# A change to a kernel

A Trainium2 kernel in raw Bass. Each change is traced through the code before it is run; then its result is given, and at the end why.

## The inputs

The reference program's inputs, by name, type and shape:

~~~text
x: float32 [6250, 128]
src: int32 [106250]
dst: int32 [106250]
edge_weight: float32 [106250]
L0_gnn_W1: float32 [257, 128]
L0_gnn_b1: float32 [128]
L0_gnn_W2: float32 [128, 128]
L0_gnn_b2: float32 [128]
L0_gnn_U1: float32 [256, 128]
L0_gnn_c1: float32 [128]
L0_gnn_U2: float32 [128, 128]
L0_gnn_c2: float32 [128]
L1_gnn_factors: float32 [6250, 128]
L1_gnn_Wm: float32 [256, 128]
L1_gnn_bm: float32 [128]
L1_gnn_Wc: float32 [256, 128]
L1_gnn_bc: float32 [128]
L2_gnn_W: float32 [4, 128, 32]
L2_gnn_a_l: float32 [4, 32]
L2_gnn_a_r: float32 [4, 32]
L3_gnn_W_in: float32 [2, 128, 128]
L3_gnn_W_out: float32 [2, 128, 128]
~~~

## The kernel

This version passes the check below. Parts that the changes do not touch are left out, as marked.

~~~python
from contextlib import ExitStack
import concourse.bass as bass
from concourse import mybir
P = 128
E = 106250
N = 6250
F = 128
HEADS = 4
HID = F // HEADS
EB = 512
CT = EB // P
NB = -(-E // EB)
NB += -NB % CT
EP = NB * EB
T = EP // P
TC = -(-T // P)
TL = T - (TC - 1) * P
NG = -(-N // EB)
NT = NG * CT
NP = NT * P
SLOTS = 4
STRETCH = 8
assert NB % (2 * STRETCH) == 0 and STRETCH * CT * 4 == P
# ... lines 24 to 31 left out
def steps(eng, n, unroll, *pieces):
    last = max(lag for lag, _ in pieces)
    head = -(-(last + unroll) // unroll) * unroll
    main = max(head, n - n % unroll)
    def alone(i):
        for lag, f in pieces:
            if 0 <= i - lag < n:
                f((i - lag) // unroll, (i - lag) % unroll)
    for i in range(min(head, n + last)):
        alone(i)
    if main > head:
        with eng.Fori(head // unroll, main // unroll) as r:
            for u in range(unroll):
                for lag, f in pieces:
                    d = u - lag
                    f(r + d // unroll if d // unroll else r, d % unroll)
    for i in range(main, n + last):
        alone(i)
def gnn_program(nc, a, out):
# ... lines 51 to 55 left out
    def sem(name):
        return ctx.enter_context(nc.semaphore(name))
    def dram(name, shape, dt=F32):
        return nc.dram_tensor(name, shape, dt, kind="Internal").ap()
    with ctx:
        meta_d = dram("edge_meta", [4, EP], BF16)
        weight_d = dram("edge_weight_padded", [1, EP])
        dst_d = dram("dst_rows", [T, P])
        last_dst_d = dram("tile_last_dst", [1, T])
# ... lines 65 to 75 left out
        x_nm = sb("x_nm", [P, NT, F])
        xT = sb("xT", [P, NP])
        src_cols = sb("src_cols", [P, T], I32)
        rank_cols = sb("rank_cols", [P, T])
        first_dst = sb("first_dst", [P, TC], I32)
        start_i = sb("start_i", [P, NT], I32)
        end_i = sb("end_i", [P, NT], I32)
        mask = sb("mask", [P, NT])
        inv_deg = sb("inv_deg", [P, NT])
# ... lines 85 to 107 left out
        NS = NB // STRETCH
        over_head = sb("over_head", [P, RT * P])
        tile_of = sb("tile_of", [P, RT]); head_of = sb("head_of", [P, HEADS]); head_ofT = sb("head_ofT", [HEADS, P])
        bar_c = sb("bar_c", [P, NS, P], BF16); first_c = sb("first_c", [P, NS, P], BF16); last_bar = sb("last_bar", [HEADS, T], BF16)
# ... lines 112 to 125 left out
        v_done = sem("v_done")
# ... lines 127 to 179 left out
        def part(q, s, unroll, n):
            lo = q * (unroll * n) + s * n
            return slice(lo, lo + n) if isinstance(q, int) else bass.ds(lo, n)
        with ExitStack() as pctx:
# ... lines 184 to 191 left out
                used[where] += words
                t = t if dt == F32 else t.bitcast(dt)
                return t.rearrange("p (a b) -> p a b", b=shape[1]) if len(shape) > 1 else t
            dst_r, src_r = carve("x", [TC, P], I32), carve("x", [TC, P], I32)
            prev_r = psb("prev_r", [P, TC], I32)
            prev_f = psb("prev_f", [P, TC])
            goes, bar, rank_b, first_b = (carve("x", [TC, P], BF16) for _ in range(4))
            begins = carve("x", [TC, P])
            dst_f, src_f, rank_f = carve("gath", [TC, P]), carve("gath", [TC, P]), carve("gath", [TC, P])
            zeros = carve("gath", [EP * F // P // (2 * NG)])
            lasts, junk = carve("gath", [T]), (carve("gath", [T]), small[:, :, :].rearrange("p a b -> p (a b)")[:, 0:T])
            node_i = psb("node_i", [P, NT], I32)
            node_f = psb("node_f", [P, NT])
            tail = psb("tail", [1, P])
            tiles = psb("tiles", [P, NT])
            tiles_i = psb("tiles_i", [P, NT], I32)
            inside = psb("inside", [P, NT])
            start_f = psb("start_f", [P, NT])
            end_f = psb("end_f", [P, NT])
            lone = psb("lone", [P, NT])
            start_t = psb("start_t", [NT, P])
            end_t = psb("end_t", [NT, P])
            found = xT[:, :].rearrange("p (t k) -> p t k", k=P)
            def psem(name):
                return pctx.enter_context(nc.semaphore(name))
            filled = psem("prep_filled"); zeroed = psem("prep_zeroed"); zero_ready = psem("prep_zero_ready")
            loaded = psem("prep_loaded"); ident_done = sem("ident_done")
            marked = psem("prep_marked"); written = psem("prep_written"); turned = psem("prep_turned")
            rows_f_ready = psem("prep_rows_f_ready"); p_done = psem("p_done"); turn_free = psem("prep_turn_free")
            dst_written = psem("prep_dst_written"); lasts_in = psem("prep_lasts_in"); tiles_ready = psem("prep_tiles_ready")
            found_in = sem("prep_found_in"); start_ready = psem("prep_start_ready"); start_out = psem("prep_start_out")
            start_written = psem("prep_start_written"); end_in = sem("prep_end_in"); back_ready = psem("prep_back_ready")
            weights_in = psem("weights_in"); heads_ready = psem("prep_heads_ready"); dst_ready = psem("prep_dst_ready"); scores_ready = psem("prep_scores_ready")
            wm_in = psem("wm_in"); fac_in = [psem(f"fac_in{s}") for s in range(SLOTS)]
            fac_last = same[0]; fac_last_ready = psem("fac_last_ready")
            fac_turned = psem("fac_turned"); fac_tab = psem("fac_tab")
            facT = psem("facT"); fac_bank_free = psem("fac_bank_free")
            fac_stored = [psem(f"fac_stored{s}") for s in range(2)]
            full = (TC - 1) * P
            rest = E // P - full
            left = E % P
            with nc.Block() as block:
                @block.sync
                def _(sp):
                    sp.wait_ge(filled, 3)
                    sp.sem_inc(filled, -3)
                    for r, t in ((dst_r, a["dst"]), (src_r, a["src"])):
                        sp.dma_start(r[:, 0:TC - 1, :], t[0:full * P].rearrange("(c p k) -> p c k", p=P, k=P)).then_inc(loaded, 16)
                        sp.dma_start(r[0:rest, TC - 1, :], t[full * P:(full + rest) * P].rearrange("(p k) -> p k", k=P)).then_inc(loaded, 16)
                        sp.dma_start(r[rest:rest + 1, TC - 1, 0:left], t[E - left:E].rearrange("(p k) -> p k", p=1)).then_inc(loaded, 16)
                    with nc.allow_non_contiguous_dma("one word of each tile"):
                        for c in range(TC):
                            lo, n = (1, P - 1) if c == 0 else (0, P if c < TC - 1 else rest + 1)
                            first = (c * P + lo - 1) * P
                            sp.dma_start(prev_r[lo:lo + n, c:c + 1],
# ... lines 247 to 266 left out
                    for c in range(TC):
                        n = P if c < TC - 1 else TL
                        sp.dma_start(dst_d[c * P:c * P + n, :], dst_f[0:n, c, :]).then_inc(dst_written, 16)
# ... lines 270 to 274 left out
                    sp.dma_start(lasts[:, :], last_dst_d[0, :].partition_broadcast(P)).then_inc(lasts_in, 16)
# ... lines 276 to 310 left out
                def _(act):
# ... lines 312 to 316 left out
                    def fill(q, s):
# ... lines 318 to 320 left out
                        for j in range(2):
                            lo = q * (2 * SLOTS) + (2 * s + j)
                            z_at = z[:, lo:lo + 1, :] if isinstance(q, int) else z[:, bass.ds(lo, 1), :]
                            act.dma_start(z_at, zeros.unsqueeze(1)).then_inc(zeroed, 16)
                    def load(q, s):
# ... lines 326 to 335 left out
                    def store(q, s):
# ... lines 337 to 346 left out
                    steps(act, NG, SLOTS, (0, load), (0, fill), (3, keep_turned), (4, store))
# ... lines 348 to 350 left out
                        act.wait_ge(fac_stored[s], 16)
                        act.sem_inc(fac_stored[s], -16)
                    act.wait_ge(fac_bank_free, 1)
                    act.sem_inc(fac_bank_free, -1)
                @block.gpsimd
                def _(pool):
                    pool.memset(dst_r[:, TC - 1, :], N).then_inc(filled, 1)
                    pool.memset(src_r[:, TC - 1, :], 0).then_inc(filled, 1)
                    pool.memset(prev_r[:, 1:TC], N).then_inc(p_done, 1)
                    pool.memset(prev_r[:, 0:1], -1).then_inc(p_done, 1)
                    pool.memset(ident[:, :], 0.0).then_inc(p_done, 1)
                    pool.memset(eps[:, :], LN_EPS).then_inc(p_done, 1)
                    pool.memset(over_head[:, :], 0.0).then_inc(p_done, 1)
                    pool.memset(tail[:, :], float(EP)).then_inc(p_done, 1)
                    pool.iota(node_i[:, :], pattern=[[P, NT]], base=0, channel_multiplier=1).then_inc(p_done, 1)
                    pool.wait_ge(p_done, 7)
                    pool.sem_inc(p_done, -7)
                    pool.sem_inc(filled, 1)
                    pool.affine_select(out=ident[:, :], in_=ident[:, :], compare_op=ALU.not_equal, fill=1.0, base=0,
                                       pattern=[[-1, P]], channel_multiplier=1).then_inc(ident_done, 1)
                    pool.affine_select(out=over_head[:, :], in_=over_head[:, :], compare_op=ALU.not_equal, fill=1.0, base=0,
                                       pattern=[[-1, RT * HEADS], [0, HID]], channel_multiplier=1).then_inc(ident_done, 1)
                    last_row = pool.to_reg(T - 1)
                    pool.wait_ge(tiles_ready, 1)
                    pool.sem_inc(tiles_ready, -1)
                    for t in range(NT):
                        pool.indirect_dma_start(out=found[:, t, :], out_offset=None, in_=dst_d[:, :],
                                                in_offset=bass.IndirectOffsetOnAxis(ap=tiles_i[:, t:t + 1], axis=0),
                                                bounds_check=last_row, oob_is_err=False).then_inc(found_in, 16)
                @block.vector
                def _(v):
                    def chain(ins):
                        ins.then_inc(v_done, 1)
                        v.wait_ge(v_done, 1)
                        v.sem_inc(v_done, -1)
                    chain(v.memset(zeros[:, :], 0.0))
                    v.sem_inc(zero_ready, 1)
                    chain(v.memset(fac_last[:, :, :], 0.0))
                    v.sem_inc(fac_last_ready, 1)
                    chain(v.memset(x_nm[:, N // P:NT, :], 0.0))
                    v.sem_inc(n_load_ready, 1)
                    for s in range(2):
                        chain(v.memset(scan[s][:, :], 0.0))
                    chain(v.memset(zero_c[:, :], 0.0))
                    chain(v.memset(max_carry[:, :], 0.0))
                    chain(v.memset(sum_carry[:, :], 0.0))
                    v.wait_ge(loaded, 16 * (6 + TC))
                    v.sem_inc(loaded, -16 * (6 + TC))
                    v.tensor_copy(dst_f[:, :, :], dst_r[:, :, :]).then_inc(v_done, 1)
                    v.tensor_copy(prev_f[:, :], prev_r[:, :]).then_inc(v_done, 1)
                    v.tensor_copy(first_dst[:, :], dst_r[:, :, 0]).then_inc(v_done, 1)
                    v.tensor_copy(node_f[:, :], node_i[:, :]).then_inc(v_done, 1)
# ... lines 403 to 409 left out
                    chain(v.tensor_scalar(bar[:, :, :], goes[:, :, :], -1.0, BIG, ALU.add, ALU.mult))
                    chain(v.tensor_scalar(begins[:, :, :], goes[:, :, :], -1.0, 1.0, ALU.mult, ALU.add))
                    chain(v.memset(begins[:, :, 0:1], 0.0))
                    for c in range(TC):
                        v.tensor_tensor_scan(rank_f[:, c, :], begins[:, c, :], begins[:, c, :], 0.0, ALU.add, ALU.max).then_inc(v_done, 1)
# ... lines 415 to 419 left out
                    chain(v.tensor_scalar(first_b[:, :, :], begins[:, :, :], -1.0, BIG, ALU.add, ALU.mult))
                    v.sem_inc(marked, 1)
                    chain(v.tensor_copy(src_f[:, :, :], src_r[:, :, :]))
                    v.sem_inc(rows_f_ready, 1)
                    for c in range(TC):
                        n = P if c < TC - 1 else TL
                        v.wait_ge(turned, 1)
                        v.sem_inc(turned, -1)
                        v.tensor_copy(src_cols[:, c * P:c * P + n], bank[c % 2][:, 0:n])
                        v.tensor_copy(rank_cols[:, c * P:c * P + n], bank[c % 2][:, P:P + n]).then_inc(turn_free, 1)
                    v.wait_ge(ident_done, 2)
                    ones_at = over_head[:, :].rearrange("p (t h d) -> p t h d", h=HEADS, d=HID)[:, :, :, 0]
                    chain(v.reduce_sum(tile_of[:, :], ones_at, mybir.AxisListType.X))
                    chain(v.reduce_sum(head_of[:, :], ones_at.rearrange("p t h -> p h t"), mybir.AxisListType.X))
                    v.sem_inc(heads_ready, 1)
                    v.wait_ge(turned, 1)
                    v.sem_inc(turned, -1)
                    chain(v.tensor_copy(head_ofT[:, :], bank[4][0:HEADS, 0:P]))
                    v.wait_ge(weights_in, 16 * 18)
                    for m, w in enumerate((al, ar)):
                        by_head = w[:, :].rearrange("p (h d) -> p h d", h=HEADS)
                        chain(v.tensor_tensor(by_head, by_head, wh[:, :, :], ALU.mult))
                        chain(v.reduce_sum(w_score[:, m, :], by_head, mybir.AxisListType.X))
                    v.sem_inc(scores_ready, 1)
                    v.wait_ge(lasts_in, 16)
                    v.sem_inc(lasts_in, -16)
                    v.sem_inc(v_done, 1)
                    with v.Fori(0, NT // 2) as q:
                        for u in range(2):
                            v.wait_ge(v_done, 1)
                            v.sem_inc(v_done, -1)
                            v.tensor_scalar(junk[u][:, :], lasts[:, :], node_f[:, bass.ds(q * 2 + u, 1)], None, ALU.is_lt, ALU.add,
                                            accum_out=tiles[:, bass.ds(q * 2 + u, 1)]).then_inc(v_done, 1)
                    v.wait_ge(v_done, 1)
                    v.sem_inc(v_done, -1)
                    chain(v.tensor_scalar(tiles[:, :], tiles[:, :], float(T - 1), None, ALU.min))
                    chain(v.tensor_copy(tiles_i[:, :], tiles[:, :]))
                    v.sem_inc(tiles_ready, 1)
                    v.wait_ge(found_in, 16 * NT)
                    v.sem_inc(v_done, 1)
                    with v.Fori(0, NT // 2) as q:
                        for u in range(2):
                            v.wait_ge(v_done, 1)
                            v.sem_inc(v_done, -1)
                            v.tensor_scalar(junk[u][:, 0:P], found[:, bass.ds(q * 2 + u, 1), :], node_f[:, bass.ds(q * 2 + u, 1)], None, ALU.is_lt, ALU.add,
                                            accum_out=inside[:, bass.ds(q * 2 + u, 1)]).then_inc(v_done, 1)
                    v.wait_ge(v_done, 1)
                    v.sem_inc(v_done, -1)
                    chain(v.scalar_tensor_tensor(start_f[:, :], tiles[:, :], float(P), inside[:, :], ALU.mult, ALU.add))
                    v.sem_inc(start_ready, 1)
                    v.wait_ge(turned, 1)
                    v.sem_inc(turned, -1)
                    chain(v.tensor_copy(start_t[:, :], bank[2][0:NT, 0:P]))
                    v.sem_inc(start_out, 1)
                    v.wait_ge(turned, 1)
                    v.sem_inc(turned, -1)
                    chain(v.tensor_copy(end_f[:, :], bank[3][:, 0:NT]))
                    chain(v.tensor_tensor(lone[:, :], end_f[:, :], start_f[:, :], ALU.subtract))
                    chain(v.tensor_scalar(mask[:, :], lone[:, :], 1.0, None, ALU.min))
                    chain(v.tensor_scalar(inv_deg[:, :], lone[:, :], 1.0, None, ALU.max))
                    chain(v.reciprocal(inv_deg[:, :], inv_deg[:, :]))
                    chain(v.tensor_tensor(inv_deg[:, :], inv_deg[:, :], mask[:, :], ALU.mult))
                    chain(v.tensor_scalar(end_f[:, :], end_f[:, :], -1.0, 0.0, ALU.add, ALU.max))
                    chain(v.tensor_copy(end_i[:, :], end_f[:, :]))
                    chain(v.tensor_scalar(lone[:, :], mask[:, :], -FAR, FAR, ALU.mult, ALU.add))
                    chain(v.tensor_tensor(lone[:, :], lone[:, :], start_f[:, :], ALU.add))
                    chain(v.tensor_copy(start_i[:, :], lone[:, :]))
                    for at in (start_i, end_i):
                        v.tensor_scalar(node_i[:, :], at[:, :], P - 1, 2, ALU.bitwise_and, ALU.logical_shift_left).then_inc(v_done, 1)
                        v.tensor_scalar(tiles_i[:, :], at[:, :], 7, CT - 1, ALU.logical_shift_right, ALU.bitwise_and).then_inc(v_done, 1)
                        v.wait_ge(v_done, 2)
                        v.sem_inc(v_done, -2)
                        chain(v.tensor_tensor(node_i[:, :], node_i[:, :], tiles_i[:, :], ALU.bitwise_or))
# ... lines 493 to 495 left out
                def _(pe):
# ... lines 497 to 525 left out
                    steps(pe, NG, SLOTS, (0, turn), (1, product))
                    pe.wait_ge(start_ready, 1)
                    pe.sem_inc(start_ready, -1)
                    pe.transpose(bank[2][0:NT, 0:P], start_f[:, :], ident[:, :]).then_inc(turned, 1)
                    pe.wait_ge(end_in, 16)
                    pe.sem_inc(end_in, -16)
                    pe.transpose(bank[3][:, 0:NT], end_t[:, :], ident[0:NT, 0:NT]).then_inc(turned, 1)
# ... lines 533 to 555 left out
        def node_phase(k):
# ... lines 557 to 577 left out
            with nc.Block() as block:
                @block.gpsimd
                def _(pool):
                    last_row = pool.to_reg(EP - 1)
                    def gather(q, s):
# ... lines 583 to 587 left out
                        for c in range(CT):
                            pool.indirect_dma_start(out=gath[s][:, c, 0:width], out_offset=None, in_=from_d[:, :],
                                                    in_offset=bass.IndirectOffsetOnAxis(ap=idx[s][:, c:c + 1], axis=0),
                                                    bounds_check=last_row, oob_is_err=False).then_inc(node_got[s], 16)
                    def scatter(q, s):
# ... lines 593 to 597 left out
                        for c in range(CT):
                            pool.indirect_dma_start(out=first_d[:, :],
                                                    out_offset=bass.IndirectOffsetOnAxis(ap=scatter_idx[s][:, c:c + 1], axis=0),
                                                    in_=recv_o[s][:, c, :], in_offset=None,
                                                    bounds_check=last_row, oob_is_err=False).then_inc(scattered[s], 16)
                    work = [(8 if gathers else 0, scatter)] * makes_recv + [(0, gather)] * gathers
                    if work:
                        steps(pool, NG, 2, *work)
                @block.sync
                def _(sp):
# ... lines 608 to 618 left out
                    if work:
                        steps(sp, NG, 2, *work)
# ... lines 621 to 628 left out
                def _(v):
                    def chain(ins, n=1):
                        ins.then_inc(v_done, 1)
                        v.wait_ge(v_done, n)
                        v.sem_inc(v_done, -n)
                    def tiled(t):
                        return t[:, :].rearrange("p (t f) -> p t f", f=F)
                    def aggregate(q, s):
# ... lines 637 to 642 left out
                        if k == 1:
                            chain(v.tensor_tensor(o, g, b2[:, :].unsqueeze(1).to_broadcast([P, CT, F]), ALU.add))
                            chain(v.tensor_tensor(o, o, tile_mask.to_broadcast([P, CT, F]), ALU.mult))
                        elif k == 3:
                            h = head_sum[:, :].rearrange("p (t h) -> p t h", h=HEADS)
                            chain(v.tensor_scalar(h, gath[s][:, :, F:F + HEADS], 1e-16, None, ALU.add))
# ... lines 649 to 663 left out
                    def update(q, s):
# ... lines 665 to 676 left out
                        if k == 1:
                            chain(v.tensor_tensor(y, r, c2[:, :].unsqueeze(1).to_broadcast([P, CT, F]), ALU.add))
                            chain(v.tensor_tensor(y, x, y, ALU.add))
                        elif k == 2:
                            chain(v.tensor_tensor(y, x, r, ALU.add))
                            chain(v.tensor_tensor(y, x, y, ALU.add))
                        elif k == 3:
                            chain(v.tensor_tensor(y, x, agg[s][:, :, :], ALU.add))
# ... lines 685 to 687 left out
                        else:
                            chain(v.tensor_tensor(y, x, r, ALU.add))
# ... lines 690 to 747 left out
                    steps(v, NG, 2, *work)
# ... lines 749 to 757 left out
                def _(act):
                    def chain(ins):
                        ins.then_inc(a_done, 1)
                        act.wait_ge(a_done, 1)
                        act.sem_inc(a_done, -1)
# ... lines 763 to 801 left out
                    steps(act, NG, 2, *work)
# ... lines 803 to 807 left out
                def _(pe):
# ... lines 809 to 849 left out
                    steps(pe, NG, 2, *work)
# ... lines 851 to 854 left out
        def edge_phase(k):
# ... lines 856 to 862 left out
            rounds = NB // SLOTS
            with nc.Block() as block:
                @block.gpsimd
                def _(pool):
                    last_row = pool.to_reg(NP - 1)
                    if expands:
                        for c in range(TC):
                            pool.indirect_dma_start(out=firsts[c // CT][:, c % CT, :], out_offset=None, in_=recv_d[:, :],
                                                    in_offset=bass.IndirectOffsetOnAxis(ap=first_dst[:, c:c + 1], axis=0),
                                                    bounds_check=last_row, oob_is_err=False).then_inc(firsts_got, 16)
                    def gather(q, s):
# ... lines 874 to 880 left out
                        for c in range(CT):
                            pool.indirect_dma_start(out=landed[s][:, c, 0:width], out_offset=None, in_=table[:, :],
                                                    in_offset=bass.IndirectOffsetOnAxis(ap=idx[s][:, c:c + 1], axis=0),
                                                    bounds_check=last_row, oob_is_err=False).then_inc(gathered[s], 16)
                    if k != 2:
                        steps(pool, NB, SLOTS, (0, gather))
# ... lines 887 to 891 left out
                def _(sp):
# ... lines 893 to 902 left out
                    def load(q, s):
                        sp.wait_ge(e_meta_free, 1)
                        sp.sem_inc(e_meta_free, -1)
                        lo, hi = marks
                        sp.dma_start(meta[s][:, lo:hi, :], meta_d[lo:hi, part(q, s, SLOTS, EB)].partition_broadcast(P)).then_inc(meta_in[s], 16)
# ... lines 908 to 920 left out
                    def store(q, s):
# ... lines 922 to 924 left out
                    steps(sp, NB, SLOTS, (0, load), *[(3, keep_factor)] * (k == 1), (5, store))
                @block.tensor
                def _(pe):
# ... lines 928 to 959 left out
                    def turn_back(q, s):
# ... lines 961 to 967 left out
                    steps(pe, NB, SLOTS, (0, senders), *[(1, message)] * (k == 1), (3 if expands else 2, turn_back))
                @block.scalar
                def _(act):
                    def chain(ins):
                        ins.then_inc(a_done, 1)
                        act.wait_ge(a_done, 1)
                        act.sem_inc(a_done, -1)
                    def indices(q, s):
# ... lines 976 to 987 left out
                    def keep_rows(q, s):
# ... lines 989 to 1002 left out
                    ahead = [(0, indices)] * (k != 2)
                    steps(act, NB, SLOTS, (4, first), *ahead, (7 if expands else 5, keep_rows))
# ... lines 1005 to 1008 left out
                def _(v):
# ... lines 1010 to 1013 left out
                    def chain(ins):
                        ins.then_inc(v_done, 1)
                        v.wait_ge(v_done, 1)
                        v.sem_inc(v_done, -1)
                    def same_receiver(q, s):
# ... lines 1019 to 1024 left out
                    def reduce(q, s):
# ... lines 1026 to 1039 left out
                        chain(v.tensor_tensor_scan(scan[s % 2][:, :], go_on, src, scan[1 - s % 2][:, EB - 1:EB],
                                                   ALU.add if k == 1 else ALU.mult, ALU.max if k == 1 else ALU.add))
# ... lines 1042 to 1044 left out
                    if expands:
                        steps(v, NB, SLOTS, (0, same_receiver), (2, reduce))
                    else:
                        steps(v, NB, SLOTS, (0, reduce))
            started["edge"] += k != 2
        def attention_phase():
            U, SB = 2 * STRETCH, STRETCH
# ... lines 1052 to 1054 left out
            with nc.Block() as block:
                @block.gpsimd
                def _(pool):
                    last_row = pool.to_reg(NP - 1)
                    for c in range(TC):
                        pool.indirect_dma_start(out=firsts[c // CT][:, c % CT, :], out_offset=None, in_=recv_d[:, :],
                                                in_offset=bass.IndirectOffsetOnAxis(ap=first_dst[:, c:c + 1], axis=0),
                                                bounds_check=last_row, oob_is_err=False).then_inc(firsts_got, 16)
                    def gather(q, s):
# ... lines 1064 to 1067 left out
                        for c in range(CT):
                            pool.indirect_dma_start(out=gath[s][:, c, :], out_offset=None, in_=att_d[:, :],
                                                    in_offset=bass.IndirectOffsetOnAxis(ap=idx[s][:, c:c + 1], axis=0),
                                                    bounds_check=last_row, oob_is_err=False).then_inc(t_gathered[s], 16)
                    steps(pool, NB, U, (0, gather))
                @block.sync
                def _(sp):
                    sp.wait_ge(n_scat_all, 1)
                    sp.sem_inc(n_scat_all, -1)
                    sp.wait_ge(firsts_got, 16 * (firsts_before + TC))
                    by_tile = first_d.rearrange("(b p c) f -> b p c f", p=P, c=CT)
                    for c in range(TC):
                        n = P if c < TC - 1 else TL
                        sp.dma_start(by_tile[c * P // CT:(c * P + n) // CT, 0, :, :], firsts[c // CT][0:n, c % CT, :]).then_inc(n_first_out, 16)
                    sp.wait_ge(n_first_out, 16 * TC)
                    sp.sem_inc(n_first_out, -16 * TC)
                    for h in range(HEADS):
                        for t, m in ((bar_c, 2), (first_c, 3)):
                            sp.dma_start(t[h::HEADS, :, :], meta_d[m, :].rearrange("(b t e) -> t b e", t=R, e=P)).then_inc(t_marks, 16)
                    with nc.allow_non_contiguous_dma("one word of each tile"):
                        sp.dma_start(last_bar[:, :], meta_d[3, :].rearrange("(t e) -> t e", e=P)[:, P - 1].partition_broadcast(HEADS)).then_inc(t_marks, 16)
                    def load(q, s):
                        sp.wait_ge(e_meta_free, 1)
                        sp.sem_inc(e_meta_free, -1)
                        sp.dma_start(meta[s % SLOTS][:, 1:2, :], meta_d[1:2, part(q, s, U, EB)].partition_broadcast(P)).then_inc(meta_in[s % SLOTS], 16)
                        sp.wait_ge(e_recv_free, 1)
                        sp.sem_inc(e_recv_free, -1)
                        sp.dma_start(recv[s % SLOTS][:, :, :], first_d[part(q, s, U, EB), :].rearrange("(p c) f -> p c f", c=CT)).then_inc(recv_in[s % SLOTS], 16)
                    def store(q, s):
                        sp.wait_ge(e_rows, 1)
                        sp.sem_inc(e_rows, -1)
                        sp.dma_start(att_scan_d[part(q, s, U, EB), :].rearrange("(p c) f -> p c f", c=CT), rows[s % SLOTS][:, :, :]).then_inc(stored[s % SLOTS], 16)
                    steps(sp, NB, U, (0, load), (13, store))
                @block.tensor
                def _(pe):
                    def receiver_scores(q, s):
                        pe.wait_ge(recv_in[s % SLOTS], 16)
                        pe.sem_inc(recv_in[s % SLOTS], -16)
                        pe.wait_ge(e_same, 1)
                        pe.sem_inc(e_same, -1)
                        pe.wait_ge(t_er_free, 1)
                        pe.sem_inc(t_er_free, -1)
                        for c in range(CT):
                            ins = pe.matmul(er_ps[:, c * HEADS:(c + 1) * HEADS], same[s % 2][:, c, :], recv[s % SLOTS][:, c, 0:F:HID], start=True, stop=True)
                        ins.then_inc(t_er, 1)
                    def stretch(q, s):
                        if s % SB != SB - 1:
                            return
                        b = s // SB
                        pe.wait_ge(t_em, 1)
                        pe.sem_inc(t_em, -1)
                        pe.wait_ge(t_cb_free, 1)
                        pe.sem_inc(t_cb_free, -1)
                        pe.transpose(cb[:, 0:P], em[b][:, :], ident[:, :]).then_inc(t_scoreT, 1)
                        pe.wait_ge(t_last, 1)
                        pe.sem_inc(t_last, -1)
# ... lines 1124 to 1138 left out
                        pe.transpose(cb[:, 0:P], sum_c[:, :], ident[:, :]).then_inc(t_sumT, 1)
                    def turn_weighted(q, s):
                        pe.wait_ge(e_msg_free, 1)
                        pe.sem_inc(e_msg_free, -1)
                        pe.wait_ge(t_weighted, 1)
                        pe.sem_inc(t_weighted, -1)
                        for c in range(CT):
                            ins = pe.transpose(wv_ps[s % 2][:, c * P:(c + 1) * P], gath[s][:, c, 0:F], ident[:, :])
                        ins.then_inc(e_msg, 1)
                        pe.wait_ge(e_pre_free, 1)
                        pe.sem_inc(e_pre_free, -1)
                        for c in range(CT):
                            t = (s % SB) * CT + c
                            ins = pe.matmul(fac_ps[s % 2][:, c * P:(c + 1) * P], over_head[:, t * P:(t + 1) * P], factor_c[s // SB][:, :], start=True, stop=True)
                        ins.then_inc(e_pre, 1)
                    def turn_back(q, s):
                        pe.wait_ge(e_scan, 1)
                        pe.sem_inc(e_scan, -1)
                        pe.wait_ge(e_back_free, 1)
                        pe.sem_inc(e_back_free, -1)
                        for c in range(CT):
                            ins = pe.transpose(back_ps[s % 2][:, c * P:(c + 1) * P], scan[s % 2][:, c * P:(c + 1) * P], ident[:, :])
                        ins.then_inc(e_back, 1)
                    steps(pe, NB, U, (9, turn_weighted), (11, turn_back), (0, receiver_scores), (1, stretch))
                @block.scalar
                def _(act):
                    def chain(ins):
                        ins.then_inc(a_done, 1)
                        act.wait_ge(a_done, 1)
                        act.sem_inc(a_done, -1)
                    def indices(q, s):
                        act.activation(idx[s][:, :], src_cols[:, part(q, s, U, CT)], ACT.Copy).then_inc(t_idx, 1)
                    def stretch(q, s):
                        if s % SB != SB - 1:
                            return
                        b = s // SB
                        act.wait_ge(t_below, 1)
                        act.sem_inc(t_below, -1)
                        act.activation(weight_c[:, :], below_c[:, :], ACT.Exp, scale=-1.0).then_inc(a_done, 1)
                        act.activation(factor_c[b][:, :], drop_c[:, :], ACT.Exp, scale=-1.0).then_inc(a_done, 1)
                        act.wait_ge(a_done, 2)
                        act.sem_inc(a_done, -2)
                        act.sem_inc(t_exp_p, 1)
                        act.sem_inc(t_exp_v, 1)
                        act.wait_ge(t_sumT, 1)
                        act.sem_inc(t_sumT, -1)
                        chain(act.activation(sum_em[b][:, :], cb[:, 0:P], ACT.Copy))
                        act.sem_inc(t_cb_free, 1)
                    def keep_weighted(q, s):
                        act.wait_ge(e_msg, 1)
                        act.sem_inc(e_msg, -1)
                        act.sem_inc(t_gath_free, 1)
                        act.wait_ge(e_hid_free, 1)
                        act.sem_inc(e_hid_free, -1)
                        chain(act.activation(hid[s % 2][:, :], wv_ps[s % 2][:, :], ACT.Copy))
                        act.sem_inc(e_msg_free, 1)
                        act.sem_inc(e_hid, 1)
                    def keep_rows(q, s):
                        act.wait_ge(e_back, 1)
                        act.sem_inc(e_back, -1)
                        act.sem_inc(e_scan_free, 1)
                        if not (isinstance(q, int) and q * U + s < SLOTS):
                            act.wait_ge(stored[s % SLOTS], 16)
                            act.sem_inc(stored[s % SLOTS], -16)
                        act.activation(rows[s % SLOTS][:, :, 0:F], back_ps[s % 2][:, :].rearrange("p (c f) -> p c f", f=F), ACT.Copy).then_inc(a_done, 1)
                        lo = (s % SB) * CT * HEADS
                        act.activation(rows[s % SLOTS][:, :, F:F + HEADS], sum_em[s // SB][:, lo:lo + CT * HEADS].rearrange("p (c h) -> p c h", h=HEADS), ACT.Copy).then_inc(a_done, 1)
                        act.wait_ge(a_done, 2)
                        act.sem_inc(a_done, -2)
                        act.sem_inc(e_back_free, 1)
                        act.sem_inc(e_rows, 1)
                    steps(act, NB, U, (9 + 7, keep_weighted), (11 + 7, keep_rows), (0, indices), (1 + 7, stretch))
                    for s in range(SLOTS):
                        act.wait_ge(stored[s], 16)
                        act.sem_inc(stored[s], -16)
                @block.vector
                def _(v):
                    for s in range(2):
                        v.wait_ge(scattered[s], 16 * CT * scatters * ((NG + 1 - s) // 2))
                    v.sem_inc(n_scat_all, 1)
                    def chain(ins):
                        ins.then_inc(v_done, 1)
                        v.wait_ge(v_done, 1)
                        v.sem_inc(v_done, -1)
                    v.wait_ge(t_marks, 16 * (2 * HEADS + 1))
                    v.sem_inc(t_marks, -(16 * (2 * HEADS + 1)))
                    def same_receiver(q, s):
                        v.wait_ge(meta_in[s % SLOTS], 16)
                        v.sem_inc(meta_in[s % SLOTS], -16)
                        v.wait_ge(e_same_free, 1)
                        v.sem_inc(e_same_free, -1)
                        v.tensor_tensor(same[s % 2][:, :, :], meta[s % SLOTS][:, 1, :].rearrange("p (c e) -> p c e", e=P),
                                        rank_cols[:, part(q, s, U, CT)].unsqueeze(2).to_broadcast([P, CT, P]), ALU.is_equal).then_inc(e_same, 1)
                    def scores(q, s):
                        v.wait_ge(t_er, 1)
# ... lines 1234 to 1237 left out
                        lo = (s % SB) * CT * HEADS
                        v.wait_ge(t_gathered[s], (q + 1) * (16 * CT))
                        chain(v.tensor_tensor(em[s // SB][:, lo:lo + CT * HEADS].rearrange("p (c h) -> p c h", h=HEADS),
                                              gath[s][:, :, F:F + HEADS], er_ps[:, 0:CT * HEADS].rearrange("p (c h) -> p c h", h=HEADS), ALU.add))
                        v.sem_inc(t_er_free, 1)
                    def stretch(q, s):
# ... lines 1244 to 1252 left out
                        chain(v.tensor_tensor_scan(max_in[:, :], bar, scoreT, -BIG, ALU.add, ALU.max))
# ... lines 1254 to 1257 left out
                        chain(v.tensor_tensor_scan(max_carry[:, 1:R + 1], last_bar[:, part(q, b, 2, R)], cb[0:HEADS, P:P + R], max_carry[:, 0:1], ALU.add, ALU.max))
# ... lines 1259 to 1266 left out
                        chain(v.scalar_tensor_tensor(max_c[:, 1:P + 1], first, max_c[:, 0:1], max_in[:, :], ALU.add, ALU.max))
                        v.scalar_tensor_tensor(below_c[:, :], max_c[:, 1:P + 1], -1e9, scoreT, ALU.max, ALU.subtract).then_inc(v_done, 1)
                        v.scalar_tensor_tensor(drop_c[:, :], max_c[:, 0:P], -1e9, bar, ALU.max, ALU.add).then_inc(v_done, 1)
# ... lines 1270 to 1275 left out
                        v.tensor_tensor_scan(sum_in[:, :], factor_c[b][:, :], weight_c[:, :], 0.0, ALU.mult, ALU.add).then_inc(v_done, 1)
                        v.tensor_tensor_scan(left_c[:, :], factor_c[b][:, :], zero_c[:, :], 1.0, ALU.mult, ALU.add).then_inc(v_done, 1)
# ... lines 1278 to 1290 left out
                        chain(v.tensor_tensor_scan(sum_carry[:, 1:R + 1], last_c[:, R:2 * R], last_c[:, 0:R], sum_carry[:, 0:1], ALU.mult, ALU.add))
                        v.sem_inc(t_dcarry, 1)
                        v.wait_ge(t_dcarryT, 1)
                        v.sem_inc(t_dcarryT, -1)
                        chain(v.tensor_tensor(spread[:, 0:R], cb[:, 384:384 + R], tile_of[:, :], ALU.mult))
                        v.reduce_sum(carried[:, :], spread[:, 0:R], mybir.AxisListType.X).then_inc(v_done, 1)
                        v.tensor_copy(sum_carry[:, 0:1], sum_carry[:, R:R + 1]).then_inc(v_done, 1)
                        v.wait_ge(v_done, 2)
                        v.sem_inc(v_done, -2)
                        chain(v.scalar_tensor_tensor(sum_c[:, :], left_c[:, :], carried[:, 0:1], sum_in[:, :], ALU.mult, ALU.add))
                        v.sem_inc(t_sum, 1)
                    def weigh(q, s):
                        lo = (s % SB) * CT * HEADS
                        w = weight_em[s // SB][:, lo:lo + CT * HEADS].rearrange("p (c h) -> p c h", h=HEADS).unsqueeze(3).to_broadcast([P, CT, HEADS, HID])
                        wh_rows = gath[s][:, :, 0:F].rearrange("p c (h d) -> p c h d", h=HEADS)
                        v.tensor_tensor(wh_rows, wh_rows, w, ALU.mult).then_inc(t_weighted, 1)
                    def add_up(q, s):
                        v.wait_ge(e_pre, 1)
                        v.sem_inc(e_pre, -1)
                        v.wait_ge(e_hid, 1)
                        v.sem_inc(e_hid, -1)
                        v.wait_ge(e_scan_free, 1)
                        v.sem_inc(e_scan_free, -1)
                        chain(v.tensor_tensor_scan(scan[s % 2][:, :], fac_ps[s % 2][:, :], hid[s % 2][:, :], scan[1 - s % 2][:, EB - 1:EB], ALU.mult, ALU.add))
                        v.sem_inc(e_pre_free, 1)
                        v.sem_inc(e_hid_free, 1)
                        v.sem_inc(e_scan, 1)
                    steps(v, NB, U, (9, weigh), (10, add_up), (0, same_receiver), (1, scores), (1, stretch))
        node_phase(0)
        for k in range(1, 6):
            if k == 3:
                attention_phase()
            else:
                edge_phase(k)
            if k <= 3:
                started["firsts"] += TC
            node_phase(k)
_INS = ['x', 'src', 'dst', 'edge_weight', 'L0_gnn_W1', 'L0_gnn_b1', 'L0_gnn_W2', 'L0_gnn_b2', 'L0_gnn_U1', 'L0_gnn_c1',
        'L0_gnn_U2', 'L0_gnn_c2', 'L1_gnn_factors', 'L1_gnn_Wm', 'L1_gnn_bm', 'L1_gnn_Wc', 'L1_gnn_bc', 'L2_gnn_W',
        'L2_gnn_a_l', 'L2_gnn_a_r', 'L3_gnn_W_in', 'L3_gnn_W_out']
def kernel(**inputs):
    import numpy as _np
    import concourse.bacc as _bacc
    from concourse import mybir as _mybir
    from concourse.bass_utils import run_bass_kernel_spmd as _run
    nc = _bacc.Bacc("TRN2", target_bir_lowering=False, num_devices=1)
    arrays, args = {}, {}
    for name in _INS:
        array = _np.ascontiguousarray(inputs[name])
        arrays[f"in_{name}_dram"] = array
        args[name] = nc.dram_tensor(f"in_{name}_dram", array.shape, _mybir.dt.from_np(array.dtype), kind="ExternalInput").ap()
    out = nc.dram_tensor("out_0_dram", (N, F), F32, kind="ExternalOutput").ap()
# ... lines 1343 to 1345 left out
~~~

## The check

Each version is built for the chip and then run in the instruction-level simulator with its race detector on. The run must end, and the outputs must be finite and agree with the reference within bounds. A version can fail by a data race, a semaphore race, a deadlock, NaN or inf, wrong values, a read of memory that it has not written, or a refusal by the build. The simulator fills memory that was never written with NaN and refuses most reads of bytes that still belong to an earlier tile. The race detector takes semaphore waits and drains, with what follows from them, as order. Queue order serves between TensorE's matmuls and transposes, except in the row-tile case below; on another engine it does not order a compute instruction's write after an earlier compute instruction's read, whatever the distance. It also counts as data races, when nothing orders them, two engines on one PSUM bank and 32-partition quadrant, reads included; two matmuls from different row tiles of one tiling mode into one bank and quadrant; and two Pool instructions in which different Q7 cores both read or both write the same 16 partitions, the cores being counted from each operand's start partition. A wait on an engine's compute instruction covers its earlier compute instructions. Most reads of SBUF or PSUM bytes last written under another tensor's name are refused, padding included.

## Change 1, to the kernel above

~~~diff
--- before.py
+++ after.py
@@ -1097,7 +1097,7 @@
                         sp.wait_ge(e_rows, 1)
                         sp.sem_inc(e_rows, -1)
                         sp.dma_start(att_scan_d[part(q, s, U, EB), :].rearrange("(p c) f -> p c f", c=CT), rows[s % SLOTS][:, :, :]).then_inc(stored[s % SLOTS], 16)
-                    steps(sp, NB, U, (0, load), (13, store))
+                    steps(sp, NB, U, (0, load), (9, store))
                 @block.tensor
                 def _(pe):
                     def receiver_scores(q, s):
@@ -1159,7 +1159,7 @@
                         for c in range(CT):
                             ins = pe.transpose(back_ps[s % 2][:, c * P:(c + 1) * P], scan[s % 2][:, c * P:(c + 1) * P], ident[:, :])
                         ins.then_inc(e_back, 1)
-                    steps(pe, NB, U, (9, turn_weighted), (11, turn_back), (0, receiver_scores), (1, stretch))
+                    steps(pe, NB, U, (5, turn_weighted), (7, turn_back), (0, receiver_scores), (1, stretch))
                 @block.scalar
                 def _(act):
                     def chain(ins):
@@ -1207,7 +1207,7 @@
                         act.sem_inc(a_done, -2)
                         act.sem_inc(e_back_free, 1)
                         act.sem_inc(e_rows, 1)
-                    steps(act, NB, U, (9 + 7, keep_weighted), (11 + 7, keep_rows), (0, indices), (1 + 7, stretch))
+                    steps(act, NB, U, (5 + 7, keep_weighted), (7 + 7, keep_rows), (0, indices), (1 + 7, stretch))
                     for s in range(SLOTS):
                         act.wait_ge(stored[s], 16)
                         act.sem_inc(stored[s], -16)
@@ -1315,7 +1315,7 @@
                         v.sem_inc(e_pre_free, 1)
                         v.sem_inc(e_hid_free, 1)
                         v.sem_inc(e_scan, 1)
-                    steps(v, NB, U, (9, weigh), (10, add_up), (0, same_receiver), (1, scores), (1, stretch))
+                    steps(v, NB, U, (5, weigh), (6, add_up), (0, same_receiver), (1, scores), (1, stretch))
         node_phase(0)
         for k in range(1, 6):
             if k == 3:
~~~

### Trace

1. The diff, hunk by hunk:
   - sync: `store` lag 13 → 9 (`rows`, `stored`, `e_rows`).
   - tensor: `turn_weighted` 9 → 5 and `turn_back` 11 → 7 (`gath`, `wv_ps`, `fac_ps`, `factor_c`, `back_ps`, `scan`).
   - scalar: `keep_weighted` 16 → 12 and `keep_rows` 18 → 14 (`hid`, `rows`, `sum_em`); `stretch` stays at lag 8.
   - vector: `weigh` 9 → 5 and `add_up` 10 → 6 (`gath`, `weight_em`, `scan`); `scores` and `stretch` stay at lag 1.
   - No shape, bank or semaphore name changes.

2. When does a stretch complete? `STRETCH = 8`, U = 16, SB = 8. `stretch` returns when `s % SB != SB - 1`, so it acts for blocks 7, 15, 23 and so on. At lag 1 the vector and tensor queues run it at trips 8, 16, 24. On scalar, at lag 8, it runs at trips 15, 23, 31. Its products serve all eight blocks of b = s // SB.

3. Vector queue, old lags: `weigh(0)` ran at trip 9, one trip after the stretch of blocks 0 to 7 at trip 8. `weigh(7)` ran at trip 16, listed before the next stretch. So lag 9 is exactly the first lag at which block 0 follows its own stretch.

4. Vector queue, new lags: `weigh(0)` runs at trip 5, where `scores` is only at block 4. It reads `weight_em[s // SB][:, lo:lo + CT * HEADS]` with s = 0, buffer 0, columns 0 to 15. Could a wait inside `weigh` hold it? The body has no wait; it ends in `.then_inc(t_weighted, 1)`. Could the weights already exist? They derive from `weight_c`, the Exp of `below_c`. `below_c` comes from `max_c` in the vector stretch, at trip 8 of this same queue. The stretch needs `em[b]` complete over blocks 0 to 7, and `scores(7)` runs at trip 8. The store to `weight_em` is in left-out lines, but no valid weights for this stretch can precede trip 8. Trips 5, 6, 7 and 8 weigh blocks 0 to 3 from a buffer with no attention weights in it; at trip 8 `weigh(3)` is listed before `stretch`.

5. Tensor queue: `turn_weighted(0)` runs at trip 5 and waits for `e_msg_free`, `t_weighted` and `e_pre_free`. None concerns `factor_c`. Its matmul reads `factor_c[s // SB][:, :]`, b = 0. The writer is `act.activation(factor_c[b][:, :], drop_c[:, :], ACT.Exp, scale=-1.0)` in the scalar stretch at trip 15, after `t_below`. So blocks 0 to 3 multiply by a `factor_c[0]` not yet written in this phase.

6. Scalar queue: `keep_rows(0)` at trip 14 copies `sum_em[0]`, whose copy from `cb` is in `stretch` at trip 15. That is a third early read. `keep_rows(1)` at trip 15 is listed before `stretch` as well.

7. Does a deadlock come before these reads? Scalar trips 0 to 11 run only `indices`, which has no wait. Vector trips 0 to 4 run `same_receiver` and `scores`, whose needs (loads, gathers, matmuls) the diff leaves alone. Sync reaches `store(0)` only at trip 9, after `load(9)`. Nothing therefore blocks `weigh(0)` at vector trip 5. Further on, scalar trip 15 needs `e_msg` of block 3, from tensor trip 8 and vector `weigh(3)` at trip 8, both ahead of their stretches. `e_back` of block 1 needs `add_up(1)` at vector trip 7. No cycle shows.

8. Is there a race first? The tensor read of `factor_c[0]` for block 3 precedes the trip 8 transpose `cb[:, 0:P]` on the same queue. The stretch passes through `t_scoreT` to vector and `t_below` to scalar, so the later Exp write follows the read. The read of `gath` by `weigh` still follows its block's `t_gathered` wait in `scores`, at trip 1 for block 0.

9. What do later trips hold? Blocks 8 to 11 read buffer 1 at trips 13 to 16, before its first fill in the trip 16 stretch. Blocks 16 to 19 read buffer 0 with the weights of blocks 0 to 7: finite but wrong. The first-trip faults come earlier.

10. Ranking: `weigh(0)` at vector trip 5 is met first, on every schedule, since queue order alone puts it before its producer. `weight_em`, `factor_c` and `sum_em` have no printed write before the stretch, so the expected failure is a read of unwritten bytes. NaN carried through the scan would be the next symptom, and wrong values only if an unseen line had filled the buffers. The forecast is G.

Verdict before the run: it reads memory that it has not written, or goes out of bounds (chance of passing: 2 in 100).

### Result

The version produced NaN or inf.

~~~text
NonfiniteError: scan0 has 32 nonfinite elements, 25%
~~~

## Why change 1 failed

Another version passed the same check. Against the failing version (the hunks that bear on the fault; 4 others are left out):

~~~diff
--- before.py
+++ after.py
@@ -1097,7 +1106,7 @@
                         sp.wait_ge(e_rows, 1)
                         sp.sem_inc(e_rows, -1)
                         sp.dma_start(att_scan_d[part(q, s, U, EB), :].rearrange("(p c) f -> p c f", c=CT), rows[s % SLOTS][:, :, :]).then_inc(stored[s % SLOTS], 16)
-                    steps(sp, NB, U, (0, load), (9, store))
+                    steps(sp, NB, U, (0, load), (13, store))
                 @block.tensor
                 def _(pe):
                     def receiver_scores(q, s):
@@ -1159,7 +1168,7 @@
                         for c in range(CT):
                             ins = pe.transpose(back_ps[s % 2][:, c * P:(c + 1) * P], scan[s % 2][:, c * P:(c + 1) * P], ident[:, :])
                         ins.then_inc(e_back, 1)
-                    steps(pe, NB, U, (5, turn_weighted), (7, turn_back), (0, receiver_scores), (1, stretch))
+                    steps(pe, NB, U, (9, turn_weighted), (11, turn_back), (0, receiver_scores), (1, stretch))
                 @block.scalar
                 def _(act):
                     def chain(ins):
@@ -1207,7 +1216,7 @@
                         act.sem_inc(a_done, -2)
                         act.sem_inc(e_back_free, 1)
                         act.sem_inc(e_rows, 1)
-                    steps(act, NB, U, (5 + 7, keep_weighted), (7 + 7, keep_rows), (0, indices), (1 + 7, stretch))
+                    steps(act, NB, U, (9 + 7, keep_weighted), (11 + 7, keep_rows), (0, indices), (1 + 7, stretch))
                     for s in range(SLOTS):
                         act.wait_ge(stored[s], 16)
                         act.sem_inc(stored[s], -16)
@@ -1315,7 +1324,7 @@
                         v.sem_inc(e_pre_free, 1)
                         v.sem_inc(e_hid_free, 1)
                         v.sem_inc(e_scan, 1)
-                    steps(v, NB, U, (5, weigh), (6, add_up), (0, same_receiver), (1, scores), (1, stretch))
+                    steps(v, NB, U, (9, weigh), (10, add_up), (0, same_receiver), (1, scores), (1, stretch))
         node_phase(0)
         for k in range(1, 6):
             if k == 3:
~~~

The rule comes from the code. The weights of blocks 0 to 7 exist only after the vector `stretch` that acts at `s % SB == SB - 1`, which at lag 1 is trip 8. With `(5, weigh)`, blocks 0 to 3 are weighed at trips 5 to 8, and `weigh` is listed before `stretch`. `weigh` contains no wait. In the same way, `turn_weighted` reads `factor_c[s // SB]` ahead of its Exp.

`add_up` puts the product into `scan`. Its initial operand `scan[1 - s % 2][:, EB - 1:EB]` is [128, 1]. The 32 bad elements are 25% of 128, and 32 is `HID`, the width of one head. The read is likely that carry in an odd block, the earliest being `add_up(1)` at vector trip 7. Both `weight_em` and `factor_c` are applied head by head. Why only one head is bad stays open.

The repair restores `(9, weigh), (10, add_up)`, `(9, turn_weighted), (11, turn_back)`, the `9 + 7` and `11 + 7` of scalar, and `(13, store)`. `weigh(0)` then runs at trip 9, after the stretch. That cures the order and does more than silence the check.

A chip would be harmed too (not run): the queue's own program order has the weights used before they are made, so leftover bytes would be multiplied in.

The trace in hindsight. The forecast was right about the cause, and step 4 decided it: `weigh(0)` at trip 5 against a stretch at trip 8, with no wait between. Recounted, its trips 5 to 8 and columns 0 to 15 hold, as do the early reads in steps 5 and 6.

Step 10 misplaced the symptom: it had "NaN carried through the scan would be the next symptom" after a refused read, but the message is the non-finite `scan0` itself. The result bears out step 7 in that no deadlock came before it. Steps 4 and 10 rested on left-out writes of `weight_em`, and both said so. The early reads of `factor_c` and `sum_em` are gone from the passing version too, since its lags are restored.

To carry over. When the lag of a pipelined stage is cut, compare the new trip of the first block in each group with the trip at which the once-per-group producer acts, and look for a wait in the consumer that covers the gap.
